# A change to a kernel

A Trainium2 kernel in raw Bass. Each change is traced through the code before it is run; then its result is given, and at the end why.

## The inputs

The reference program's inputs, by name, type and shape:

~~~text
x: float32 [4, 1024, 256]
ctx_1024: float32 [4, 77, 256]
_lenS2: int32 [4]
L0_attn_ln_w: float32 [256]
L0_attn_ln_b: float32 [256]
L0_attn_Wq: float32 [256, 256]
L0_attn_Wk: float32 [256, 256]
L0_attn_Wv: float32 [256, 512]
L0_attn_conv_q: float32 [256, 4]
L0_attn_conv_k: float32 [256, 4]
L0_attn_conv_v: float32 [512, 4]
L0_attn_Wb: float32 [256, 4]
L0_attn_Wa: float32 [256, 4]
L0_attn_A_log: float32 [4]
L0_attn_dt_bias: float32 [4]
L0_attn_Wg: float32 [256, 512]
L0_attn_norm_w: float32 [128]
L0_attn_Wo: float32 [512, 256]
L0_xattn_Wq: float32 [256, 1024]
L0_xattn_Wk: float32 [256, 1024]
L0_xattn_Wv: float32 [256, 1024]
L0_xattn_Wo: float32 [1024, 256]
L0_xattn_q_norm_w: float32 [64]
L0_xattn_k_norm_w: float32 [64]
L0_ffn_router_w: float32 [8, 256]
L0_ffn_gate_w: float32 [8, 256, 512]
L0_ffn_gate_b: float32 [8, 512]
L0_ffn_up_w: float32 [8, 256, 512]
L0_ffn_up_b: float32 [8, 512]
L0_ffn_down_w: float32 [8, 512, 256]
L0_ffn_down_b: float32 [8, 256]
~~~

## The kernel

This version passes the check below. Parts that the changes do not touch are left out, as marked.

~~~python
from contextlib import ExitStack, contextmanager
import numpy as np
import concourse.bass as bass
from concourse import mybir
P = 128
F32 = mybir.dt.float32
I32 = mybir.dt.int32
ALU = mybir.AluOpType
ACT = mybir.ActivationFunctionType
AX_X = mybir.AxisListType.X
BATCH, SEQ, D = 4, 1024, 256
KD = D // P
TILES = BATCH * SEQ // P
BLK = 4
BT = BLK * P
BLOCKS = TILES // BLK
H, HK, HV, TAPS = 4, 64, 128, 4
DK, DV = H * HK, H * HV
QKV = 2 * DK + DV
CHUNKS = SEQ // P
EPS = 1e-5
NORM_EPS = 1e-6
G_BETA, G_CUM, G_END, G_NEG, G_ALL = 0, H, 2 * H, 3 * H, 4 * H
GATES = 4 * H + 2
DECAY_FLOOR = -200.0
XH, XD, CTX = 16, 64, 77
XW = XH * XD
KC = CTX + CTX % 2
NE, FF = 8, 512
FK = FF // P
ENT = 4
FT = (TILES * P * 2) // P + NE - 1
REGION = TILES + 1
C_ID, C_LE, C_GT, C_GE, C_ONE = 0, P, 2 * P, 3 * P, 4 * P
HP = P // 2
# ... lines 36 to 39 left out
C_LT = C_BLK + 2
C_IOTA = C_LT + P
C_COL = C_IOTA + P
# ... lines 43 to 56 left out
        at = C_LEV + n * HP // 2
        c[:, at:at + HP // 2] = (r // (2 * s) == k[:, :HP // 2] // s) & (r % (2 * s) >= s)
    one, other = np.arange(256) // 16, np.arange(256) % 16
# ... lines 60 to 72 left out
def stage_semaphores(nc):
    taken = []
    def sem(name):
        taken.append(nc.alloc_semaphore(name=name))
        return taken[-1]
    yield sem
    nc.clear_and_free_semaphores(taken)
    nc.all_engine_barrier()
def project_stage(nc, a, s):
    with ExitStack() as ctx:
        sb = lambda n, shape: ctx.enter_context(nc.sbuf_tensor(n, shape, F32))
        bank = lambda n: ctx.enter_context(nc.psum_tensor(n, [P, 512], F32))
        sem = ctx.enter_context(stage_semaphores(nc))
# ... lines 86 to 89 left out
        con = s["con"]
# ... lines 91 to 97 left out
        eps = sb("eps1", [P, 2])
# ... lines 99 to 109 left out
        ss = sb("ss1", [P, BLK, 2 * H])
# ... lines 111 to 124 left out
        weights_in = sem("weights_in")
# ... lines 126 to 132 left out
        sd_done = sem("sd_done")
# ... lines 134 to 149 left out
        sq_done = sem("sq_done")
        ss_done = sem("ss_done")
        norm_sd = sem("norm_sd")
        norm_r = sem("norm_r")
        scaled = sem("scaled")
# ... lines 155 to 171 left out
        block = ctx.enter_context(nc.Block())
# ... lines 173 to 234 left out
        def _(pool):
            nc.gpsimd.memset(eps[:, 0:1], EPS).then_inc(consts_set, 1)
            nc.gpsimd.memset(eps[:, 1:2], NORM_EPS).then_inc(consts_set, 1)
            nc.gpsimd.memset(conv_in[0][:, :, 0:TAPS - 1], 0.0).then_inc(consts_set, 1)
            def squares(i):
                for b in range(2):
                    n = i * 2 + b
                    for k in range(2):
                        pool.wait_ge(tok_taken[0], n * (NCT // 2) + k + 1)
                        pool.wait_ge(tok_taken[1], n * (NCT // 2) + k + 1)
                        pool.wait_ge(ss_done, n)
                        part = tok[b][:, :, k * DK:(k + 1) * DK]
                        nc.gpsimd.tensor_tensor(sq[:, :, k * DK:(k + 1) * DK], part, part, ALU.mult
                                                ).then_inc(sq_done, 1)
                    if b == 0:
                        pool.wait_ge(proj_taken[0], n * (NCT // 2) + NCT // 2)
                        pool.wait_ge(proj_taken[1], n * (NCT // 2) + NCT // 2)
                        pool.wait_ge(conv_done, n * NCT)
                        ones = con[:, C_ONE:C_ONE + TAPS - 1].unsqueeze(1).broadcast_to([P, NCT, TAPS - 1])
                        nc.gpsimd.tensor_tensor(conv_in[1][:, :, 0:TAPS - 1], conv_in[0][:, :, BT:BT + TAPS - 1],
                                                ones, ALU.mult).then_inc(hist_set, 1)
                    pool.wait_ge(norm_r, n * 2 + 2)
                    v = view_heads(tok[b], 0, 2 * H, HK)
                    nc.gpsimd.tensor_tensor(v, v, rn[:].unsqueeze(3).broadcast_to([P, BLK, 2 * H, HK]),
                                            ALU.mult).then_inc(scaled, 1)
            pairs(pool, squares)
# ... lines 261 to 430 left out
        def _(dve):
# ... lines 432 to 502 left out
            def blocks(i):
                for b in range(2):
# ... lines 505 to 535 left out
                    nc.vector.reciprocal(rn[:], rn[:]).then_inc(norm_r, 1)
# ... lines 537 to 539 left out
                    logits_out(n + 1)
            pairs(dve, blocks)
            gates_end()
# ... lines 543 to 549 stand in the diff
        sp.dma_start(rows[HP * k:HP * k + HP], s["cum"].rearrange("(n t r) j -> n r t j", t=2, r=2)[tile, k].unsqueeze(0)
                     .broadcast_to([HP, 2, P])).then_inc(landed, 16)
    sp.dma_start(step[:], s["step"].rearrange("(n k) j -> n k j", k=H)[tile].unsqueeze(0).broadcast_to([P, H, P])
                 ).then_inc(landed, 16)
    sp.dma_start(keys[:], s["qkvg"][tile, :, 0:2 * DK]).then_inc(landed, 16)
def delta_stage(nc, a, s):
    with ExitStack() as ctx:
        sb = lambda n, shape: ctx.enter_context(nc.sbuf_tensor(n, shape, F32))
        sem = ctx.enter_context(stage_semaphores(nc))
        G, R, HALF = range(BATCH), range(2), range(2)
        per = lambda n, shape: [sb(f"{n}{b}", shape) for b in G]
        turn = lambda n, shape: [per(f"{n}{k}_", shape) for k in range(2)]
        con = s["con"]
# ... lines 563 to 574 stand in the diff
        Z = per("Z", [P, H, HP // 2])
        Z6 = U
        N16 = sb("N16", [P, LANE + B0])
        X16 = sb("X16", [P, LANE + B0])
        XT16 = sb("XT16", [P, LANE])
# ... lines 580 to 589 stand in the diff
        w = per("w", [P, H, P])
        u = per("u", [P, H, P])
        S = per("S", [P, 2, HV])
        ssum = per("ssum", [P, H])
        stats = per("stats2_", [P, 6])
        mv = per("mv2_", [P, 2])
        rstd = per("rstd2_", [P, 1])
# ... lines 597 to 602 stand in the diff
        B = [AB[k][:, 512:1024] for k in R]
        weights_in = sem("weights_in2")
        v_in = [sem(f"v_in{b}") for b in G]
        gx_in = [sem(f"gx_in{b}") for b in G]
        x1_out = [sem(f"x1_out{b}") for b in G]
        lane_out, n_in, img_set, u_out, t_out, u_in, t_in = [
            sem(f"d_{n}") for n in "lane_out n_in img_set u_out t_out u_in t_in".split()]
        names = ("set_up base_step base_done diag_done qkg_done ke_done late_done E_done qkT_done qkT_sb kk_half kk_done pk_done "
                 "qq_half qq_done pq_done z_done z_sb y_done y_sb x_done x_sb uf_sb "
                 "z6_done z6_sb y6_done u12_sb ks_done w_done u_done u_sb o_done s_done sq_done rs_sd rs_done "
                 "og_done ogT_done ogT_sb wo_done x_sum st_done mv_done sd_done r_done sh_done x1_done").split()
        (set_up, base_step, base_done, diag_done, qkg_done, ke_done, late_done, E_done, qkT_done, qkT_sb, kk_half, kk_done, pk_done,
         qq_half, qq_done, pq_done, z_done, z_sb, y_done, y_sb, x_done, x_sb, uf_sb,
# ... lines 616 to 621 stand in the diff
        half = lambda k: slice(HP * k, HP * k + HP)
        at = lambda c, b: c * BATCH + b + 1
        LEVS, SLOTS = (4, 5), 16
# ... lines 625 to 628 left out
        X_AT = {7: (4, G), 10: (5, FIRST), 11: (5, SECOND)}
        Z6_AT, Y6_AT = {12: FIRST, 13: SECOND}, {14: FIRST, 15: SECOND}
        flat = lambda t: t[:].rearrange("p k j -> p (k j)")
# ... lines 632 to 638 stand in the diff
                    due = [(k, n, n % 2, b) for k, n, b in sorted(due, reverse=True) if 0 <= n < CHUNKS]
                    for d in due:
                        tail(*d)
                    if 0 <= c + 1 < CHUNKS:
# ... lines 643 to 648 stand in the diff
                    if rest and 0 <= c + 2 < CHUNKS:
                        rest(f, c + 2)
        @block.sync
        def _(sp):
            sp.dma_start(w_o[:], a["L0_attn_Wo"].rearrange("(h p) n -> p h n", p=P)).then_inc(weights_in, 16)
            sp.dma_start(norm_w[:], a["L0_attn_norm_w"].rearrange("(p a) -> p a", a=1)).then_inc(weights_in, 16)
# ... lines 655 to 671 left out
            def inverses_out(c, k):
# ... lines 673 to 678 left out
                for n in range(NB):
                    part, lo = slice(n * B0, (n + 1) * B0), n % (NB // 2) * B0
# ... lines 681 to 695 left out
            def new(f, c, par):
# ... lines 697 to 713 left out
            def tail(f, c, par, b):
                if c + 1 == CHUNKS:
                    return
                if f == 1:
                    sp.wait_ge(w_done, at(c, b))
                    load_values(b, c + 1)
# ... lines 720 to 726 stand in the diff
                pool.wait_ge(qk_in[b], c * 80 + 80)
                if c:
                    pool.wait_ge(pq_done, at(c, b) - BATCH)
# ... lines 730 to 753 left out
            def new(f, c, par):
# ... lines 755 to 761 left out
            def tail(f, c, par, b):
# ... lines 763 to 766 left out
            nc.gpsimd.memset(eps[:], EPS).then_inc(set_up, 1)
            for t in (U_all, T_all):
                nc.gpsimd.memset(t[:], 0.0).then_inc(set_up, 1)
            for b in G:
                nc.gpsimd.memset(S[b][:], 0.0).then_inc(set_up, 1)
                for k in R:
# ... lines 773 to 779 stand in the diff
        def _(pe):
            def products(c, w, free, crossed, done):
                def round_of(pair, k):
                    for t in range(2):
                        for b, r in ((pair[0], k), (pair[1], 1 - k)):
                            rows = half(r)
# ... lines 786 to 794 left out
            def new(f, c, par):
# ... lines 796 to 810 left out
            def ready(f, c, par):
# ... lines 812 to 924 left out
            def tail(f, c, par, b):
# ... lines 926 to 930 left out
                    outputs(c, par, b)
                if f == 6:
                    gated_turned(c, b)
# ... lines 934 to 940 stand in the diff
                if f in (1, 2):
                    for b in (FIRST, SECOND)[f - 1]:
                        act.wait_ge(qkT_done, at(c, b))
                        if c:
                            act.wait_ge(qkg_done, at(c - 1, b))
                        nc.scalar.activation(flat(qkT[b]), M[b][:], ACT.Copy).then_inc(qkT_sb, 1)
            def ready(f, c, par):
# ... lines 948 to 962 left out
                if f in Y6_AT:
                    for b in Y6_AT[f]:
                        act.wait_ge(y6_done, at(c, b))
                        nc.scalar.activation(UF[par][b][0:HP, :, HP:P],
                                             M[b][0:HP, 0:4 * HP].rearrange("p (k j) -> p k j", k=H), ACT.Copy,
                                             scale=-1.0).then_inc(u12_sb, 1)
# ... lines 969 to 988 left out
            def normed(c, b):
                act.wait_ge(sh_done, at(c, b))
                nc.scalar.activation(x1t[b][:], x1t[b][:], ACT.Identity, bias=shift[b][:, 0:1],
                                     scale=rstd[b][:, 0:1]).then_inc(x1_done, 1)
            def tail(f, c, par, b):
# ... lines 994 to 997 left out
                if f == 6:
                    gated_out(c, b)
                if f == 8:
# ... lines 1001 to 1007 stand in the diff
                dve.wait_ge(qk_in[b], c * 80 + 80)
                dve.wait_ge(diag_done, at(c, b))
                nc.vector.tensor_tensor_scan(flat(E[b]), flat(step[b]), flat(E[b]), 0.0, ALU.mult, ALU.add
                                             ).then_inc(E_done, 1)
            steps = [0]
# ... lines 1013 to 1031 left out
            def each(v, m, left, right):
                shape = [P, m, m, m]
                for q in range(B0 // (2 * m)):
                    last = nc.vector.tensor_tensor(
                        v[:, q], left[:, q].unsqueeze(2).broadcast_to(shape),
                        right[:, q].rearrange("p j k -> p k j").unsqueeze(1).broadcast_to(shape), ALU.mult)
                return last
# ... lines 1039 to 1050 left out
            def new(f, c, par):
# ... lines 1052 to 1056 left out
            def rest(f, c):
# ... lines 1058 to 1139 left out
            def tail(f, c, par, b):
# ... lines 1141 to 1145 left out
                    residual(c, b)
                if f == 9:
                    norm_terms(c, b)
# ... lines 1149 to 1362 stand in the diff
        bank = lambda n: ctx.enter_context(nc.psum_tensor(n, [P, 512], F32))
        sem = ctx.enter_context(stage_semaphores(nc))
        T, R = range(BLK), range(2)
        XJ = XW // P
        KEYS = XH * CTX
        KCH = (KEYS + P - 1) // P
        SB_J = ((0, 3), (3, 6), (6, 8))
        TR_C = ((0, 4), (4, 8), (8, KCH))
# ... lines 1371 to 1373 left out
        con = s["con"]
        late, last = s["late"][:], s["last"][:]
        QN, XN, WN, VN = XJ * BT, KD * BT, KD * XW, KCH * D
        w_q = last[:, QN:QN + WN].rearrange("p (c n) -> p c n", c=KD)
        w_r = sb("w_r", [P, KD, NE])
        eps = sb("eps4", [P, 2])
        xq = late[:, 2 * QN + XN:2 * QN + XN + BLK * D].rearrange("p (t d) -> p t d", t=BLK)
        xr = sb("xr4", [P, BLK, D])
        kT = two("kT4_", [P, XJ, 2, KC])
        vw = [last[:, QN + WN:QN + WN + VN].rearrange("p (c d) -> p c d", d=D), sb("vw4_1", [P, KCH, D])]
        madd = two("madd4_", [P, CTX])
# ... lines 1385 to 1387 left out
        ss = sb("ss4", [P, BT])
# ... lines 1389 to 1421 left out
        Q, X, O = bank("xQ"), bank("xX"), bank("xO")
# ... lines 1423 to 1430 left out
        block = ctx.enter_context(nc.Block())
# ... lines 1432 to 1987 left out
def expert_stage(nc, a, s):
    with ExitStack() as ctx:
        sb = lambda n, shape, dt=F32: ctx.enter_context(nc.sbuf_tensor(n, shape, dt))
        bank = lambda n: ctx.enter_context(nc.psum_tensor(n, [P, 512], F32))
        sem = ctx.enter_context(stage_semaphores(nc))
        R, Q, W = range(4), range(2), range(8)
# ... lines 1994 to 1996 left out
        rows = [sb(f"rows6_{q}", [P, ENT]) for q in W]
# ... lines 1998 to 2016 left out
        block = ctx.enter_context(nc.Block())
# ... lines 2018 to 2021 left out
        def _(sp):
            for j in range(FT):
                q = j % 8
                if j >= 8:
                    sp.wait_ge(o_done, j - 7)
                r = sp.value_load(tile_r[0:1, j:j + 1], min_val=0, max_val=NE * REGION - 1)
                sp.dma_start(rows[q][:], lists[bass.ds(r, 1)].rearrange("n p c -> (n p) c")).then_inc(rows_in[q], 16)
# ... lines 2029 to 2188 left out
def final_stage(nc, a, s, out):
    with ExitStack() as ctx:
        sb = lambda n, shape, dt=F32: ctx.enter_context(nc.sbuf_tensor(n, shape, dt))
        sem = ctx.enter_context(stage_semaphores(nc))
        N, T = range(BLOCKS), range(BLK)
# ... lines 2194 to 2200 left out
        eps = sb("eps7", [P, 1])
        y_in = sems("y_in")
        set_up, st_done, mv_done, sd_done, r_done, sh_done, z_sum, z_done, z_out = [
            sem(f"f_{n}") for n in "set_up st_done mv_done sd_done r_done sh_done z_sum z_done z_out".split()]
        y_v = s["y"][0:2 * TILES].rearrange("(k n t) p d -> k n p t d", k=2, t=BLK)
        out_v = out.rearrange("b (c t p) d -> (b c) p t d", p=P, t=BLK)
        block = ctx.enter_context(nc.Block())
        @block.sync
        def _(sp):
            for n in N:
                if n >= 4:
                    sp.wait_ge(z_sum, n - 3)
                for k in range(2):
                    sp.dma_start(y[n % 4][:, k], y_v[k, n]).then_inc(y_in[n], 16)
            sp.wait_ge(z_out, 16 * BLOCKS)
        @block.gpsimd
        def _(pool):
            nc.gpsimd.memset(eps[:], EPS).then_inc(set_up, 1)
        @block.scalar
        def _(act):
            act.wait_ge(set_up, 1)
            def finish(n):
                act.wait_ge(sh_done, n + 1)
                for t in T:
                    last = nc.scalar.activation(z[n][:, t, :], z[n][:, t, :], ACT.Identity, bias=shift[n][:, t:t + 1],
                                                scale=rstd[n][:, t:t + 1])
                last.then_inc(z_done, 1)
                act.wait_ge(z_done, n + 1)
                act.dma_start(out_v[n], z[n][:]).then_inc(z_out, 16)
            for n in N:
                act.wait_ge(mv_done, n + 1)
                nc.scalar.activation(rstd[n][:], mv[n][:, :, 1], ACT.Sqrt, bias=eps[:, 0:1]).then_inc(sd_done, 1)
                if n:
                    finish(n - 1)
            finish(BLOCKS - 1)
        @block.vector
        def _(dve):
            def norm_terms(n):
                dve.wait_ge(sd_done, n + 1)
                nc.vector.reciprocal(rstd[n][:], rstd[n][:]).then_inc(r_done, 1)
                dve.wait_ge(r_done, n + 1)
                nc.vector.scalar_tensor_tensor(shift[n][:], mv[n][:, :, 0], -1.0, rstd[n][:], ALU.mult, ALU.mult
                                               ).then_inc(sh_done, 1)
            for n in N:
                dve.wait_ge(y_in[n], 32)
                nc.vector.tensor_tensor(z[n][:], y[n % 4][:, 0], y[n % 4][:, 1], ALU.add).then_inc(z_sum, 1)
                dve.wait_ge(z_sum, n + 1)
                for t in T:
                    nc.vector.bn_stats(stats[n][:, t, :], z[n][:, t, :]).then_inc(st_done, 1)
                dve.wait_ge(st_done, n * BLK + BLK)
                for t in T:
                    ag = nc.vector.bn_aggr(mv[n][:, t, :], stats[n][:, t, :])
                ag.then_inc(mv_done, 1)
                if n:
                    norm_terms(n - 1)
            norm_terms(BLOCKS - 1)
def build(nc, a, out):
# ... lines 2258 to 2273 left out
    with ExitStack() as kept, stage_semaphores(nc) as sem:
        sb = lambda n, shape, dt=F32: kept.enter_context(nc.sbuf_tensor(n, shape, dt))
        s["con"] = sb("con", [P, C_N])
# ... lines 2277 to 2288 stand in the diff
            s["late"] = ex("late", [P, NE * FK * D + NE * D])
            s["w_d"] = s["late"][:, 0:NE * FK * D].rearrange("p (e k d) -> p e k d", e=NE, k=FK)
            s["b_d"] = s["late"][:, NE * FK * D:NE * FK * D + NE * D].rearrange("p (e d) -> p e d", e=NE)
# ... lines 2292 to 2316 left out
~~~

## The check

Each version is built for the chip and then run in the instruction-level simulator with its race detector on. The run must end, and the outputs must be finite and agree with the reference within bounds. A version can fail by a data race, a semaphore race, a deadlock, NaN or inf, wrong values, a read of memory that it has not written, or a refusal by the build. The simulator fills memory that was never written with NaN and refuses most reads of bytes that still belong to an earlier tile. The race detector takes semaphore waits and drains, with what follows from them, as order. Queue order serves between TensorE's matmuls and transposes, except in the row-tile case below; on another engine it does not order a compute instruction's write after an earlier compute instruction's read, whatever the distance. It also counts as data races, when nothing orders them, two engines on one PSUM bank and 32-partition quadrant, reads included; two matmuls from different row tiles of one tiling mode into one bank and quadrant; and two Pool instructions in which different Q7 cores both read or both write the same 16 partitions, the cores being counted from each operand's start partition. A wait on an engine's compute instruction covers its earlier compute instructions. Most reads of SBUF or PSUM bytes last written under another tensor's name are refused, padding included.

## Change 1, to the kernel above

~~~diff
--- before.py
+++ after.py
@@ -543,7 +543,7 @@
 def first_scores(sp, s):
     tables, rows, steps, keys, landed = s["first"]
     for b in range(BATCH):
-        load_scores(sp, s, b * CHUNKS, tables[b], rows[b], steps[b], keys[b], landed[b])
+        load_scores(sp, s, b * CHUNKS, tables[b], rows[:, b], steps[:, b * H:(b + 1) * H], keys[:, b], landed[b])
 def load_scores(sp, s, tile, table, rows, step, keys, landed):
     sp.dma_start(table[:], s["gb"][tile]).then_inc(landed, 16)
     for k in range(2):
@@ -563,12 +563,13 @@
         w_o = sb("w_o", [P, H, D])
         norm_w = sb("norm_w", [P, 1])
         eps = sb("eps2", [P, 1])
-        gbt, grow, step, qk, qk_in = s["first"]
-        E = per("E", [P, H, P])
-        qkT = per("qkT", [P, 4, P])
         UNITS, B0 = BATCH * H, 16
         NB, LANE = P // B0, B0 * B0
         of_batch = lambda t: [t[:, b * H:(b + 1) * H, :] for b in G]
+        gbt, grow_all, step_all, qk_all, qk_in = s["first"]
+        grow, qk, step = [grow_all[:, b] for b in G], [qk_all[:, b] for b in G], of_batch(step_all)
+        E_all, qkT_all = sb("E", [P, UNITS, P]), sb("qkT", [P, UNITS, P])
+        E, qkT = of_batch(E_all), of_batch(qkT_all)
         PK_all = [sb(f"PK{k}_", [P, UNITS, P]) for k in range(2)]
         U_all, T_all = sb("U", [P, UNITS, HP]), sb("T", [P, UNITS, HP])
         PK, U, T = [of_batch(t) for t in PK_all], of_batch(U_all), of_batch(T_all)
@@ -580,10 +581,13 @@
         V16 = sb("V16", [P, B0 * B0 * B0 // 8])
         W16 = sb("W16", [P, HP])
         late = turn("late", [P, 2])
-        qkgT = turn("qkgT", [P, 4, P])
-        PQ = turn("PQ", [P, H, P])
-        UF = turn("UF", [P, H, P])
-        ke = turn("ke", [P, DK])
+        ROW = UNITS * P
+        even = sb("even", [P, 4 * ROW])
+        even_part = lambda k: of_batch(even[:, k * ROW:(k + 1) * ROW].rearrange("p (u j) -> p u j", j=P))
+        qkgT = [even_part(0), per("qkgT1_", [P, 4, P])]
+        PQ = [even_part(1), per("PQ1_", [P, H, P])]
+        UF = [even_part(2), per("UF1_", [P, H, P])]
+        ke = [[even[:, 3 * ROW + b * DK:3 * ROW + (b + 1) * DK] for b in G], per("ke1_", [P, DK])]
         vb = per("vb", [P, DV])
         gt = per("gt", [P, DV])
         xr = per("xr", [P, D])
@@ -597,6 +601,28 @@
         shift = per("shift2_", [P, 1])
         x1t = per("x1t", [P, D])
         og, ogT = w, u
+        XJ, PAIRS = XW // P, XW // P // 2
+        cx = grow_all[:].rearrange("p b k j -> p b (k j)")
+        w_k = qk_all[:].rearrange("p b n -> p (b n)").rearrange("p (k n) -> p k n", k=KD)
+        w_v = step_all[:].rearrange("p u j -> p (u j)").rearrange("p (k n) -> p k n", k=KD)
+        xw_o = E_all[:].rearrange("p u j -> p (u j)").rearrange("p (k n) -> p k n", k=XJ)
+        cxT = U_all[:].rearrange("p u j -> p (u j)")[:, 0:KD * BATCH * CTX].rearrange("p (k b j) -> p k b j", k=KD, b=BATCH)
+        k_sq = T_all[:].rearrange("p u j -> p (u j)")
+        k_sb = [PK_all[b // 2][:].rearrange("p u j -> p (u j)")[:, b % 2 * XW:(b % 2 + 1) * XW] for b in G]
+        v_some = qkT_all[:].rearrange("p u j -> p (u j)")
+        v_rest = sb("vT3", [P, 2 * BATCH * CTX])
+        vT = [(v_some[:, j * BATCH * CTX:(j + 1) * BATCH * CTX] if j < XJ - 2 else
+               v_rest[:, (j - XJ + 2) * BATCH * CTX:(j - XJ + 3) * BATCH * CTX]) for j in range(XJ)]
+        vw = [even[:, k * 2 * ROW:(k + 1) * 2 * ROW].rearrange("p (h d) -> p h d", d=D) for k in R]
+        kT = [t[:].rearrange("p b n -> p (b n)")[:, 0:XJ * 2 * KC].rearrange("p (j r c) -> p j r c", j=XJ, r=2)
+              for t in (qk_all, step_all)]
+        ss = per("ss3_", [P, XH])
+        nw = sb("xnw", [P, 2])
+        ctx_len = ctx.enter_context(nc.sbuf_tensor("ctx_len", [P, BATCH], I32))
+        len_f = sb("len_f", [P, BATCH])
+        valid = sb("valid", [P, BATCH])
+        madd = sb("madd3", [P, BATCH, CTX])
+        blank = sb("blank3", [P, NE * REGION, ENT])
         M = [ctx.enter_context(nc.psum_tensor(f"psM{b}", [P, 512], F32)) for b in G]
         AB = [ctx.enter_context(nc.psum_tensor(f"psAB{k}", [P, 1024], F32)) for k in R]
         A = [AB[k][:, 0:512] for k in R]
@@ -616,6 +642,14 @@
          z6_done, z6_sb, y6_done, u12_sb, ks_done, w_done, u_done, u_sb, o_done, s_done, sq_done, rs_sd, rs_done,
          og_done, ogT_done, ogT_sb, wo_done, x_sum, st_done, mv_done, sd_done, r_done, sh_done, x1_done) = [
             sem(f"d_{n}") for n in names]
+        (cx_in, cw_in, wv_in, nw_done, cxT_done, cxT_sb, k_done, vT_done, k_out, ksq_done, ss_done, ksd_done, kr_done, rm_done,
+         len_done, valid_done, m_half, madd_done, k_scaled, kT_set, kT_done, kT_sb, vT_sb, vw_done, vw_low, vw_high,
+         madd_out, blank_out, blank_set) = [
+            sem(f"c_{n}") for n in
+            ("cx_in cw_in wv_in nw_done cxT_done cxT_sb k_done vT_done k_out ksq_done ss_done ksd_done kr_done rm_done "
+             "len_done valid_done m_half madd_done k_scaled kT_set kT_done kT_sb vT_sb vw_done vw_low vw_high "
+             "madd_out blank_out blank_set").split()]
+        kT_out, vw_out = [sem(f"c_kT_out{k}") for k in R], [sem(f"c_vw_out{k}") for k in R]
         block = ctx.enter_context(nc.Block())
         head = lambda slot: 2 * (slot % 2) + slot // 2
         ident = con[:, C_ID:C_ID + P]
@@ -632,7 +666,17 @@
         lanes, image = s["lanes"], s["image"]
         def left(t, lev):
             return t.rearrange("p k (m w j) -> p k m w j", w=2, j=2 ** lev)[:, :, :, 0, :]
-        def run(new, ready, tail, after=None, rest=None):
+        KEYS_AT = {1: 0, 3: 1, 5: 2, 7: 3}
+        VALUES_AT = {2: (0, 1), 4: (2, 3), 6: (4, 5), 8: (6, 7)}
+        VT_AT = {3: (0, 1), 5: (2, 3), 7: (4, 5), 9: (6, 7)}
+        SUMS_AT, ROOTS_AT, SCALED_AT = {2: 0, 4: 1, 6: 2, 8: 3}, {3: 0, 5: 1, 7: 2, 9: 3}, {4: 0, 6: 1, 8: 2, 10: 3}
+        TURNED_AT = {9: 0, 10: 1, 11: 2, 12: 3}
+        VW_AT = {9: (0,), 10: (1,), 11: (2,), 12: (3,), 13: (4, 5), 14: (6, 7), 15: (8, 9), 16: (10, 11), 17: (12, 13),
+                 18: (14, 15)}
+        VW_OUT_AT = {12: 0, 14: 1, 16: 2, 18: 3}
+        vw_banks = lambda t: (M[2], M[3]) if t < PAIRS or t % 2 else (M[0], M[1])
+        whole = at(CHUNKS - 1, BATCH - 1)
+        def run(new, ready, tail, after=None, rest=None, context=None):
             for c in range(-2, CHUNKS + 1):
                 for f in range(SLOTS):
                     due = [((f - 4 * b) % SLOTS, c - (f < 4 * b), b) for b in G]
@@ -643,6 +687,8 @@
                         ready(f, c + 1, (c + 1) % 2)
                     if 0 <= c + 2 < CHUNKS:
                         new(f, c + 2, c % 2)
+                    if context and c >= CHUNKS - 2:
+                        context((c - CHUNKS + 1) * SLOTS + f)
                     for d in due:
                         if after:
                             after(*d)
@@ -720,7 +766,44 @@
                 if f == 8:
                     sp.wait_ge(x_sum, at(c, b))
                     load_gates(b, c + 1)
-            run(new, lambda f, c, par: None, tail)
+            def context(k):
+                if k == 3 - SLOTS:
+                    for b in G:
+                        sp.wait_ge(qkg_done, at(CHUNKS - 1, b))
+                        sp.wait_ge(ke_done, at(CHUNKS - 1, b))
+                    sp.wait_ge(qkT_done, whole)
+                    sp.wait_ge(E_done, whole)
+                    sp.wait_ge(pq_done, whole)
+                    sp.dma_start(cx[0:CTX], a["ctx_1024"].rearrange("b p d -> p b d")).then_inc(cx_in, 16)
+                    sp.dma_start(w_k, a["L0_xattn_Wk"].rearrange("(k p) n -> p k n", p=P)).then_inc(cw_in, 16)
+                    sp.dma_start(ctx_len[:], a["_lenS2"].rearrange("(a b) -> a b", a=1).broadcast_to([P, BATCH])
+                                 ).then_inc(cw_in, 16)
+                    for k, n in enumerate((a["L0_xattn_q_norm_w"], a["L0_xattn_k_norm_w"])):
+                        for r in R:
+                            sp.dma_start(nw[r * XD:(r + 1) * XD, k:k + 1], n.rearrange("(p a) -> p a", a=1)
+                                         ).then_inc(cw_in, 16)
+                    sp.dma_start(w_v, a["L0_xattn_Wv"].rearrange("(k p) n -> p k n", p=P)).then_inc(wv_in, 16)
+                    sp.dma_start(xw_o, a["L0_xattn_Wo"].rearrange("(k p) n -> p k n", p=P)).then_inc(wv_in, 16)
+                if k == 2:
+                    sp.wait_ge(madd_done, 1)
+                    sp.dma_start(s["madd"].rearrange("b p c -> p b c"), madd[:]).then_inc(madd_out, 16)
+                    sp.wait_ge(blank_set, 3)
+                    sp.dma_start(s["list"].rearrange("(p n) c -> p n c", p=P), blank[:]).then_inc(blank_out, 16)
+                if k in TURNED_AT:
+                    b = TURNED_AT[k]
+                    sp.wait_ge(kT_sb, 2 * b + 2)
+                    sp.dma_start(s["kT"][b], kT[b % 2]).then_inc(kT_out[b % 2], 16)
+                if k in VW_OUT_AT:
+                    b = VW_OUT_AT[k]
+                    sp.wait_ge(vw_low, PAIRS * (b + 1))
+                    sp.wait_ge(vw_high, PAIRS * (b + 1))
+                    sp.dma_start(s["vw"][b].rearrange("(h k) d -> k h d", k=CTX), vw[b % 2][0:CTX]).then_inc(vw_out[b % 2], 16)
+            run(new, lambda f, c, par: None, tail, context=context)
+            sp.wait_ge(madd_out, 16)
+            sp.wait_ge(blank_out, 16)
+            for k in R:
+                sp.wait_ge(kT_out[k], 32)
+                sp.wait_ge(vw_out[k], 32)
         @block.gpsimd
         def _(pool):
             def diagonal(c, b):
@@ -773,7 +856,18 @@
                     nc.gpsimd.memset(UF[k][b][:], 0.0).then_inc(set_up, 1)
             for b in G:
                 key_ends(0, b, 0)
-            run(new, lambda f, c, par: None, tail)
+            def context(k):
+                if k == 0:
+                    nc.gpsimd.memset(blank[:], 0.0).then_inc(blank_set, 1)
+                    pool.wait_ge(blank_set, 1)
+                    nc.gpsimd.tensor_scalar(blank[:, :, 1], con[:, C_COL:C_COL + 1].broadcast_to([P, NE * REGION]),
+                                            float(2 * TILES * P), None, ALU.add).then_inc(blank_set, 1)
+                    nc.gpsimd.tensor_scalar(blank[:, :, 2], con[:, C_COL:C_COL + 1].broadcast_to([P, NE * REGION]), 0.0,
+                                            None, ALU.add).then_inc(blank_set, 1)
+                if k in (8, 9):
+                    pool.wait_ge(*((k_done, BATCH) if k == 8 else (vT_done, XJ)))
+                    nc.gpsimd.memset(kT[k - 8], 0.0).then_inc(kT_set, 1)
+            run(new, lambda f, c, par: None, tail, context=context)
             for b in G:
                 pool.wait_ge(x1_out[b], 16 * CHUNKS)
         @block.tensor
@@ -934,7 +1028,66 @@
             def after(f, c, par, b):
                 if f == 6:
                     projected(c, b)
-            run(new, ready, tail, after)
+            def keys(b):
+                pe.wait_ge(*((k_out, 2 * b) if b else (cxT_sb, 2)))
+                for h in R:
+                    for c in range(KD):
+                        mm = pe.matmul(M[h][0:CTX, :], cxT[:, c, b, :], w_k[:, c, h * 512:(h + 1) * 512],
+                                       start=c == 0, stop=c == KD - 1)
+                mm.then_inc(k_done, 1)
+            def values(j):
+                if j >= 2:
+                    pe.wait_ge(vT_sb, j - 1)
+                for c in range(KD):
+                    mm = pe.matmul(M[2 + j % 2][:, 0:BATCH * CTX], w_v[:, c, j * P:(j + 1) * P],
+                                   cxT[:, c].rearrange("p b k -> p (b k)"), start=c == 0, stop=c == KD - 1)
+                mm.then_inc(vT_done, 1)
+            def keys_turned(b):
+                pe.wait_ge(k_scaled, b + 1)
+                pe.wait_ge(*((kT_sb, 2 * b) if b else (k_out, 2 * BATCH)))
+                for j in range(XJ):
+                    mm = pe.transpose(M[j // 4][:, (j % 4) * P:(j % 4) * P + CTX],
+                                      k_sb[b][0:CTX, j * P:(j + 1) * P], con[0:CTX, C_ID:C_ID + CTX])
+                mm.then_inc(kT_done, 1)
+            def values_out(t):
+                b, m = divmod(t, PAIRS)
+                if t == 0:
+                    pe.wait_ge(vT_sb, XJ)
+                elif t == PAIRS:
+                    pe.wait_ge(kT_sb, 2 * BATCH)
+                else:
+                    pe.wait_ge(vw_low, t if t < PAIRS else t - 1)
+                    pe.wait_ge(vw_high, t if t < PAIRS else t - 1)
+                for k in R:
+                    j = 2 * m + k
+                    for r in R:
+                        mm = pe.matmul(vw_banks(t)[r][0:CTX, k * D:(k + 1) * D],
+                                       vT[j][r * XD:(r + 1) * XD, b * CTX:(b + 1) * CTX], xw_o[r * XD:(r + 1) * XD, j, :],
+                                       start=True, stop=True)
+                mm.then_inc(vw_done, 1)
+            def context(k):
+                if k == 0:
+                    pe.wait_ge(cx_in, 16)
+                    pe.wait_ge(u12_sb, whole)
+                    for b in G:
+                        for c in range(KD):
+                            lo = ((b % 2) * KD + c) * P
+                            mm = pe.transpose(M[b // 2][:, lo:lo + CTX], cx[0:CTX, b, c * P:(c + 1) * P],
+                                              con[0:CTX, C_ID:C_ID + CTX])
+                        if b % 2:
+                            mm.then_inc(cxT_done, 1)
+                    pe.wait_ge(cw_in, 16 * 6)
+                if k in KEYS_AT:
+                    keys(KEYS_AT[k])
+                if k == 2:
+                    pe.wait_ge(wv_in, 32)
+                for j in VALUES_AT.get(k, ()):
+                    values(j)
+                if k in TURNED_AT:
+                    keys_turned(TURNED_AT[k])
+                for t in VW_AT.get(k, ()):
+                    values_out(t)
+            run(new, ready, tail, after, context=context)
         @block.scalar
         def _(act):
             def new(f, c, par):
@@ -1001,7 +1154,51 @@
                     deviations(c, b)
                 if f == 10:
                     normed(c, b)
-            run(new, ready, tail)
+            def context(k):
+                if k == 0:
+                    act.wait_ge(nw_done, 1)
+                    for h in R:
+                        act.wait_ge(cxT_done, h + 1)
+                        nc.scalar.activation(cxT[:, :, 2 * h:2 * h + 2].rearrange("p c b j -> p b c j"),
+                                             M[h][:].rearrange("p (b c j) -> p b c j", b=2, c=KD)[:, :, :, 0:CTX],
+                                             ACT.Copy).then_inc(cxT_sb, 1)
+                if k in KEYS_AT:
+                    b = KEYS_AT[k]
+                    act.wait_ge(k_done, b + 1)
+                    for h in R:
+                        nc.scalar.activation(k_sb[b][0:CTX, h * 512:(h + 1) * 512], M[h][0:CTX, :], ACT.Copy
+                                             ).then_inc(k_out, 1)
+                    act.wait_ge(k_out, 2 * b + 2)
+                    if b:
+                        act.wait_ge(ss_done, b)
+                    nc.scalar.activation(k_sq[0:CTX, :], k_sb[b][0:CTX, :], ACT.Square).then_inc(ksq_done, 1)
+                if k in ROOTS_AT:
+                    b = ROOTS_AT[k]
+                    act.wait_ge(ss_done, b + 1)
+                    nc.scalar.activation(ss[b][0:CTX, :], ss[b][0:CTX, :], ACT.Sqrt, bias=eps[0:CTX, 0:1], scale=1.0 / XD
+                                         ).then_inc(ksd_done, 1)
+                if k in TURNED_AT:
+                    b = TURNED_AT[k]
+                    act.wait_ge(kT_done, b + 1)
+                    act.wait_ge(kT_set, 2)
+                    if b >= 2:
+                        act.wait_ge(kT_out[b % 2], 16)
+                    for h in R:
+                        for r in R:
+                            rows = slice(r * XD, (r + 1) * XD)
+                            y = nc.scalar.activation(kT[b % 2][rows, 4 * h:4 * h + 4, r, 0:CTX],
+                                                     M[h][rows, :].rearrange("p (c j) -> p c j", c=4)[:, :, 0:CTX],
+                                                     ACT.Copy, scale=nw[rows, 0:1])
+                        y.then_inc(kT_sb, 1)
+                for t in VW_AT.get(k, ()):
+                    b, m = divmod(t, PAIRS)
+                    act.wait_ge(vw_done, t + 1)
+                    if b >= 2 and m == 0:
+                        act.wait_ge(vw_out[b % 2], 16)
+                    nc.scalar.activation(vw[b % 2][0:CTX, 4 * m:4 * m + 3:2, :],
+                                         vw_banks(t)[0][0:CTX, :].rearrange("p (k d) -> p k d", d=D), ACT.Copy
+                                         ).then_inc(vw_low, 1)
+            run(new, ready, tail, context=context)
         @block.vector
         def _(dve):
             def decays(c, b):
@@ -1149,214 +1346,47 @@
             def after(f, c, par, b):
                 if f == 3:
                     gated(c, b)
-            run(new, ready, tail, after, rest)
-def context_stage(nc, a, s):
-    with ExitStack() as ctx:
-        sb = lambda n, shape: ctx.enter_context(nc.sbuf_tensor(n, shape, F32))
-        bank = lambda n: ctx.enter_context(nc.psum_tensor(n, [P, 512], F32))
-        sem = ctx.enter_context(stage_semaphores(nc))
-        XJ = XW // P
-        G = range(BATCH)
-        per = lambda n, shape: [sb(f"{n}{b}", shape) for b in G]
-        con = s["con"]
-        w_k = sb("xw_k", [P, KD, XW])
-        w_v = sb("xw_v", [P, KD, XW])
-        w_o = sb("xw_o", [P, XJ, D])
-        nw = sb("xnw", [P, 2])
-        eps = sb("eps3", [P, 1])
-        cx = sb("cx", [P, BATCH, D])
-        cxT = sb("cxT", [P, KD, BATCH, CTX])
-        k_sb = per("k_sb", [P, XW])
-        k_sq = sb("k_sq", [P, XW])
-        vT = sb("vT3", [P, XJ, BATCH, CTX])
-        vw = per("vw3_", [P, XH, D])
-        ss = per("ss3_", [P, XH])
-        kT = per("kT3_", [P, XJ, 2, KC])
-        ctx_len = ctx.enter_context(nc.sbuf_tensor("ctx_len", [P, BATCH], I32))
-        len_f = sb("len_f", [P, BATCH])
-        valid = sb("valid", [P, BATCH])
-        madd = sb("madd3", [P, BATCH, CTX])
-        blank = sb("blank3", [P, NE * REGION, ENT])
-        ps_c = [bank(f"ps_c{h}") for h in range(2)]
-        ps_k = [bank(f"ps_k{h}") for h in range(2)]
-        ps_v = [bank(f"ps_v{h}") for h in range(2)]
-        ps_kT = [bank(f"ps_kT{h}") for h in range(2)]
-        (ctx_in, weights_in, wv_in, set_up, nw_done, cxT_done, cxT_sb, k_done, vT_done, k_out, sq_done, ss_done,
-         sd_done, r_done, rm_done, len_done, valid_done, m_half, madd_done, k_scaled, kT_done, kT_sb, vT_sb,
-         vw_done, vw_low, vw_high, stored, blank_set) = [
-            sem(f"c_{n}") for n in
-            ("ctx_in weights_in wv_in set_up nw_done cxT_done cxT_sb k_done vT_done k_out sq_done ss_done sd_done "
-             "r_done rm_done len_done valid_done m_half madd_done k_scaled kT_done kT_sb vT_sb vw_done vw_low vw_high "
-             "stored blank_set").split()]
-        block = ctx.enter_context(nc.Block())
-        PAIRS = XJ // 2
-        def vw_banks(b, m):
-            return (ps_c, ps_v)[(b * PAIRS + m) % 2]
-        @block.sync
-        def _(sp):
-            sp.dma_start(cx[0:CTX], a["ctx_1024"].rearrange("b p d -> p b d")).then_inc(ctx_in, 16)
-            sp.dma_start(w_k[:], a["L0_xattn_Wk"].rearrange("(k p) n -> p k n", p=P)).then_inc(weights_in, 16)
-            sp.dma_start(ctx_len[:], a["_lenS2"].rearrange("(a b) -> a b", a=1).broadcast_to([P, BATCH])
-                         ).then_inc(weights_in, 16)
-            for k, w in enumerate((a["L0_xattn_q_norm_w"], a["L0_xattn_k_norm_w"])):
-                for r in range(2):
-                    sp.dma_start(nw[r * XD:(r + 1) * XD, k:k + 1], w.rearrange("(p a) -> p a", a=1)
-                                 ).then_inc(weights_in, 16)
-            sp.dma_start(w_v[:], a["L0_xattn_Wv"].rearrange("(k p) n -> p k n", p=P)).then_inc(wv_in, 16)
-            sp.dma_start(w_o[:], a["L0_xattn_Wo"].rearrange("(k p) n -> p k n", p=P)).then_inc(wv_in, 16)
-            sp.wait_ge(madd_done, 1)
-            sp.dma_start(s["madd"].rearrange("b p c -> p b c"), madd[:]).then_inc(stored, 16)
-            sp.wait_ge(blank_set, 3)
-            sp.dma_start(s["list"].rearrange("(p n) c -> p n c", p=P), blank[:]).then_inc(stored, 16)
-            for b in G:
-                sp.wait_ge(kT_sb, 2 * b + 2)
-                sp.dma_start(s["kT"][b], kT[b][:]).then_inc(stored, 16)
-                sp.wait_ge(vw_low, PAIRS * (b + 1))
-                sp.wait_ge(vw_high, PAIRS * (b + 1))
-                sp.dma_start(s["vw"][b].rearrange("(h k) d -> k h d", k=CTX), vw[b][0:CTX]).then_inc(stored, 16)
-            sp.wait_ge(stored, 16 * (2 + 2 * BATCH))
-        @block.gpsimd
-        def _(pool):
-            nc.gpsimd.memset(eps[:], EPS).then_inc(set_up, 1)
-            for b in G:
-                nc.gpsimd.memset(kT[b][:], 0.0).then_inc(set_up, 1)
-            nc.gpsimd.memset(blank[:], 0.0).then_inc(blank_set, 1)
-            pool.wait_ge(blank_set, 1)
-            nc.gpsimd.tensor_scalar(blank[:, :, 1], con[:, C_COL:C_COL + 1].broadcast_to([P, NE * REGION]),
-                                    float(2 * TILES * P), None, ALU.add).then_inc(blank_set, 1)
-            nc.gpsimd.tensor_scalar(blank[:, :, 2], con[:, C_COL:C_COL + 1].broadcast_to([P, NE * REGION]), 0.0, None,
-                                    ALU.add).then_inc(blank_set, 1)
-        @block.tensor
-        def _(pe):
-            pe.wait_ge(ctx_in, 16)
-            for b in G:
-                for c in range(KD):
-                    lo = ((b % 2) * KD + c) * P
-                    mm = pe.transpose(ps_c[b // 2][:, lo:lo + CTX], cx[0:CTX, b, c * P:(c + 1) * P],
-                                      con[0:CTX, C_ID:C_ID + CTX])
-                if b % 2:
-                    mm.then_inc(cxT_done, 1)
-            pe.wait_ge(weights_in, 16 * 6)
-            pe.wait_ge(cxT_sb, 2)
-            def values(j):
-                if j >= 2:
-                    pe.wait_ge(vT_sb, j - 1)
-                for c in range(KD):
-                    mm = pe.matmul(ps_v[j % 2][:, 0:BATCH * CTX], w_v[:, c, j * P:(j + 1) * P],
-                                   cxT[:, c].rearrange("p b k -> p (b k)"), start=c == 0, stop=c == KD - 1)
-                mm.then_inc(vT_done, 1)
-            def keys_turned(b):
-                pe.wait_ge(k_scaled, b + 1)
-                if b:
-                    pe.wait_ge(kT_sb, 2 * b)
-                for j in range(XJ):
-                    mm = pe.transpose(ps_kT[j // 4][:, (j % 4) * P:(j % 4) * P + CTX],
-                                      k_sb[b][0:CTX, j * P:(j + 1) * P], con[0:CTX, C_ID:C_ID + CTX])
-                mm.then_inc(kT_done, 1)
-            def values_out(b, m):
-                turn = b * PAIRS + m
-                if turn >= 2:
-                    pe.wait_ge(vw_low, turn - 1)
-                    pe.wait_ge(vw_high, turn - 1)
-                for k in range(2):
-                    j = 2 * m + k
-                    for r in range(2):
-                        mm = pe.matmul(vw_banks(b, m)[r][0:CTX, k * D:(k + 1) * D],
-                                       vT[r * XD:(r + 1) * XD, j, b, :], w_o[r * XD:(r + 1) * XD, j, :],
-                                       start=True, stop=True)
-                mm.then_inc(vw_done, 1)
-            for b in G:
-                if b:
-                    pe.wait_ge(k_out, 2 * b)
-                for h in range(2):
-                    for c in range(KD):
-                        mm = pe.matmul(ps_k[h][0:CTX, :], cxT[:, c, b, :], w_k[:, c, h * 512:(h + 1) * 512],
-                                       start=c == 0, stop=c == KD - 1)
-                mm.then_inc(k_done, 1)
-                if b == 0:
-                    pe.wait_ge(wv_in, 32)
-                values(2 * b)
-                values(2 * b + 1)
-            pe.wait_ge(vT_sb, XJ)
-            for b in G:
-                keys_turned(b)
-                for m in range(PAIRS):
-                    values_out(b, m)
-        @block.scalar
-        def _(act):
-            act.wait_ge(set_up, 1 + BATCH)
-            act.wait_ge(nw_done, 1)
-            for h in range(2):
-                act.wait_ge(cxT_done, h + 1)
-                nc.scalar.activation(cxT[:, :, 2 * h:2 * h + 2].rearrange("p c b j -> p b c j"),
-                                     ps_c[h][:].rearrange("p (b c j) -> p b c j", b=2, c=KD)[:, :, :, 0:CTX],
-                                     ACT.Copy).then_inc(cxT_sb, 1)
-            for b in G:
-                act.wait_ge(k_done, b + 1)
-                for h in range(2):
-                    nc.scalar.activation(k_sb[b][0:CTX, h * 512:(h + 1) * 512], ps_k[h][0:CTX, :], ACT.Copy
-                                         ).then_inc(k_out, 1)
-                act.wait_ge(k_out, 2 * b + 2)
-                if b:
-                    act.wait_ge(ss_done, b)
-                nc.scalar.activation(k_sq[0:CTX, :], k_sb[b][0:CTX, :], ACT.Square).then_inc(sq_done, 1)
-            for b in G:
-                act.wait_ge(ss_done, b + 1)
-                nc.scalar.activation(ss[b][0:CTX, :], ss[b][0:CTX, :], ACT.Sqrt, bias=eps[0:CTX, 0:1], scale=1.0 / XD
-                                     ).then_inc(sd_done, 1)
-            for b in G:
-                act.wait_ge(kT_done, b + 1)
-                for h in range(2):
-                    for r in range(2):
-                        rows = slice(r * XD, (r + 1) * XD)
-                        y = nc.scalar.activation(kT[b][rows, 4 * h:4 * h + 4, r, 0:CTX],
-                                                 ps_kT[h][rows, :].rearrange("p (c j) -> p c j", c=4)[:, :, 0:CTX],
-                                                 ACT.Copy, scale=nw[rows, 0:1])
-                    y.then_inc(kT_sb, 1)
-                for m in range(PAIRS):
-                    act.wait_ge(vw_done, b * PAIRS + m + 1)
-                    nc.scalar.activation(vw[b][0:CTX, 4 * m:4 * m + 3:2, :],
-                                         vw_banks(b, m)[0][0:CTX, :].rearrange("p (k d) -> p k d", d=D), ACT.Copy
-                                         ).then_inc(vw_low, 1)
-        @block.vector
-        def _(dve):
-            dve.wait_ge(weights_in, 16 * 6)
-            nc.vector.tensor_tensor(nw[:, 0:1], nw[:, 0:1], nw[:, 1:2], ALU.mult).then_inc(nw_done, 1)
-            nc.vector.tensor_scalar(len_f[:], ctx_len[:], 1.0, None, ALU.mult).then_inc(len_done, 1)
-            dve.wait_ge(len_done, 1)
-            nc.vector.tensor_tensor(valid[:], con[:, C_COL:C_COL + 1].broadcast_to([P, BATCH]), len_f[:], ALU.is_lt
-                                    ).then_inc(valid_done, 1)
-            for b in G:
-                nc.vector.tensor_scalar(madd[:, b], con[:, C_IOTA:C_IOTA + CTX], len_f[:, b:b + 1], None, ALU.is_lt
-                                        ).then_inc(m_half, 1)
-            dve.wait_ge(m_half, BATCH)
-            nc.vector.tensor_scalar(madd[:], madd[:], -1.0, 1e30, ALU.add, ALU.mult).then_inc(madd_done, 1)
-            dve.wait_ge(valid_done, 1)
-            def scaled(b):
-                dve.wait_ge(sd_done, b + 1)
-                nc.vector.reciprocal(ss[b][0:CTX, :], ss[b][0:CTX, :]).then_inc(r_done, 1)
-                dve.wait_ge(r_done, b + 1)
-                nc.vector.tensor_scalar(ss[b][0:CTX, :], ss[b][0:CTX, :], valid[0:CTX, b:b + 1], None, ALU.mult
-                                        ).then_inc(rm_done, 1)
-                dve.wait_ge(rm_done, b + 1)
-                v = k_sb[b][0:CTX, :].rearrange("p (h d) -> p h d", d=XD)
-                nc.vector.tensor_tensor(v, v, ss[b][0:CTX, :].unsqueeze(2).broadcast_to([CTX, XH, XD]), ALU.mult
-                                        ).then_inc(k_scaled, 1)
-            for b in G:
-                for j in (2 * b, 2 * b + 1):
+            def context(k):
+                if k == -2:
+                    dve.wait_ge(cw_in, 16 * 6)
+                    nc.vector.tensor_tensor(nw[:, 0:1], nw[:, 0:1], nw[:, 1:2], ALU.mult).then_inc(nw_done, 1)
+                    nc.vector.tensor_scalar(len_f[:], ctx_len[:], 1.0, None, ALU.mult).then_inc(len_done, 1)
+                    dve.wait_ge(len_done, 1)
+                    nc.vector.tensor_tensor(valid[:], con[:, C_COL:C_COL + 1].broadcast_to([P, BATCH]), len_f[:], ALU.is_lt
+                                            ).then_inc(valid_done, 1)
+                    for b in G:
+                        nc.vector.tensor_scalar(madd[:, b], con[:, C_IOTA:C_IOTA + CTX], len_f[:, b:b + 1], None, ALU.is_lt
+                                                ).then_inc(m_half, 1)
+                    dve.wait_ge(m_half, BATCH)
+                    nc.vector.tensor_scalar(madd[:], madd[:], -1.0, 1e30, ALU.add, ALU.mult).then_inc(madd_done, 1)
+                    dve.wait_ge(valid_done, 1)
+                for j in VT_AT.get(k, ()):
                     dve.wait_ge(vT_done, j + 1)
-                    nc.vector.tensor_copy(vT[:, j].rearrange("p b k -> p (b k)"), ps_v[j % 2][:, 0:BATCH * CTX]
-                                          ).then_inc(vT_sb, 1)
-                dve.wait_ge(sq_done, b + 1)
-                nc.vector.tensor_reduce(ss[b][0:CTX, :], k_sq[0:CTX, :].rearrange("p (h d) -> p h d", d=XD), AX_X,
-                                        ALU.add).then_inc(ss_done, 1)
-            for b in G:
-                scaled(b)
-                for m in range(PAIRS):
-                    dve.wait_ge(vw_done, b * PAIRS + m + 1)
-                    nc.vector.tensor_copy(vw[b][0:CTX, 4 * m + 1:4 * m + 4:2, :],
-                                          vw_banks(b, m)[1][0:CTX, :].rearrange("p (k d) -> p k d", d=D)
-                                          ).then_inc(vw_high, 1)
+                    nc.vector.tensor_copy(vT[j], M[2 + j % 2][:, 0:BATCH * CTX]).then_inc(vT_sb, 1)
+                if k in SUMS_AT:
+                    b = SUMS_AT[k]
+                    dve.wait_ge(ksq_done, b + 1)
+                    nc.vector.tensor_reduce(ss[b][0:CTX, :], k_sq[0:CTX, :].rearrange("p (h d) -> p h d", d=XD), AX_X,
+                                            ALU.add).then_inc(ss_done, 1)
+                if k in SCALED_AT:
+                    b = SCALED_AT[k]
+                    dve.wait_ge(ksd_done, b + 1)
+                    nc.vector.reciprocal(ss[b][0:CTX, :], ss[b][0:CTX, :]).then_inc(kr_done, 1)
+                    dve.wait_ge(kr_done, b + 1)
+                    nc.vector.tensor_scalar(ss[b][0:CTX, :], ss[b][0:CTX, :], valid[0:CTX, b:b + 1], None, ALU.mult
+                                            ).then_inc(rm_done, 1)
+                    dve.wait_ge(rm_done, b + 1)
+                    v = k_sb[b][0:CTX, :].rearrange("p (h d) -> p h d", d=XD)
+                    nc.vector.tensor_tensor(v, v, ss[b][0:CTX, :].unsqueeze(2).broadcast_to([CTX, XH, XD]), ALU.mult
+                                            ).then_inc(k_scaled, 1)
+                for t in VW_AT.get(k, ()):
+                    b, m = divmod(t, PAIRS)
+                    dve.wait_ge(vw_done, t + 1)
+                    if b >= 2 and m == 0:
+                        dve.wait_ge(vw_out[b % 2], 16)
+                    nc.vector.tensor_copy(vw[b % 2][0:CTX, 4 * m + 1:4 * m + 4:2, :],
+                                          vw_banks(t)[1][0:CTX, :].rearrange("p (k d) -> p k d", d=D)).then_inc(vw_high, 1)
+            run(new, ready, tail, after, rest, context)
 def cross_stage(nc, a, s):
     with ExitStack() as ctx:
         sb = lambda n, shape: ctx.enter_context(nc.sbuf_tensor(n, shape, F32))
@@ -2277,12 +2307,12 @@
         s["tile_e"] = sb("tile_e", [P, FT], I32)
         s["tile_r"] = sb("tile_r", [P, FT], I32)
         with ExitStack() as first:
-            each = lambda n, shape: [first.enter_context(nc.sbuf_tensor(f"{n}{b}", shape, F32)) for b in range(BATCH)]
-            s["first"] = (each("gbt", [P, GATES]), each("grow", [P, 2, P]), each("step", [P, H, P]),
-                          each("qk", [P, 2 * DK]), [sem(f"qk_in{b}") for b in range(BATCH)])
+            one = lambda n, shape: first.enter_context(nc.sbuf_tensor(n, shape, F32))
+            s["first"] = ([one(f"gbt{b}", [P, GATES]) for b in range(BATCH)], one("grows", [P, BATCH, 2, P]),
+                          one("steps", [P, BATCH * H, P]), one("qks", [P, BATCH, 2 * DK]),
+                          [sem(f"qk_in{b}") for b in range(BATCH)])
             project_stage(nc, a, s)
             delta_stage(nc, a, s)
-        context_stage(nc, a, s)
         with ExitStack() as experts:
             ex = lambda n, shape, dt=F32: experts.enter_context(nc.sbuf_tensor(n, shape, dt))
             s["w_gu"] = ex("w_gu", [P, NE, KD, 2 * FF])
~~~

### Trace

1. Hunks, in order.
 - `first_scores`: passes slices of three merged tensors.
 - `delta_stage` buffers: `grow/step/qk/E/qkT` become slices of `*_all`. Parity 0 of `qkgT/PQ/UF/ke` moves into `even`.
 - Aliases: `cx, w_k, w_v, xw_o, cxT, k_sq, k_sb, vT, vw, kT`; new `v_rest, ss, nw, ctx_len, len_f, valid, madd, blank`.
 - Semaphores: 29 `c_` names, plus `kT_out` and `vw_out`, two each.
 - Tables `KEYS_AT`..`VW_OUT_AT`, `vw_banks`, `whole`; `run` gains `context`.
 - SP, Pool, PE, ACT and DVE each gain a `context`; PSUM use is M[0..3].
 - `context_stage` is removed; `build` allocates the merged tensors.

2. Shapes. `qk_all` holds 4*512 = 2048 = KD*XW. `step_all` 16*128 = 2048 = KD*XW. `E_all` 2048 = XJ*D = 8*256. `grow_all` gives 256 = D per batch. `cxT` takes 2*4*77 = 616 of U's 1024. `k_sq` 1024 = XW. Each `PK_all` holds two `k_sb` of 1024. `v_some` takes 6*308 = 1848 of 2048 and `v_rest` 616. `vw[k]` 4096 = 2*ROW. `kT` 8*2*78 = 1248 of 2048. All fit, and each alias keeps its tensor's name, so the stale-name rule is not met.

3. Space. Additions are 2464 + 256 + 8 + 16 + 32 + 1232 + 4224 = 8232 bytes per partition. Merging changes no other total. The printed delta tensors come to about 174 KiB, so about 182 KiB with these. The Trainium skill's SBUF page gives about 208 KiB usable. The size of `con` is in lines left out, so the total cannot be formed; the printed part leaves about 26 KiB. The 33 new semaphores beside roughly 70 stay under the 256 on the core, of which some are reserved.

4. Time base. `k = (c - 7)*16 + f`: c=6 gives -16..-1, c=7 gives 0..15, c=8 gives 16..31. `new` for chunk 7 runs at c=5, `ready` at c=6, and its tails at c=7 and 8. Chunk 6's last tails (b=3) end at c=7, f=11.

5. Does SP overwrite live inputs at k=-13? It waits `qkg_done`, `ke_done`, `qkT_done`, `E_done` and `pq_done` for chunk 7. The scan reads `step` and writes `E`, ending in `E_done`. Pool's `diagonal` rewrites E after `pq_done` of the chunk before, so `pq_done` is the mark of E's last use. `qk` feeds the transposes and the key ends, both waited. The reads of `grow` are in lines left out; the `qkg_done` wait covers the product built from it.

6. Can SP block there for ever? Its later duties are gates and values of following chunks. At c=6, f=4 it loads chunk 6 gates for b=3, which that tail uses around c=7. Values for chunk 7, b=1 come at c=6, f=5, for a tail starting at c=7, f=4. ACT's `new` waits `qkg_done, at(c - 1, b)` at f=1,2, so in steady state chunk 7's scaled keys are due by c=6, f=2, before the SP wait at f=3. The slot of `key_ends` is in lines left out. However, a qk reload for chunk c+1 must precede `new(c+1)` at f=1, so the key ends of chunk c cannot trail far behind either. No printed cycle appears.

7. DVE at k=-2 waits `cw_in` 96: w_k, ctx_len and four `nw` loads are six DMAs, 96. `wv_in` 32 is two. Each wait is for the full sum.

8. PE at k=0 waits `cx_in`, then `u12_sb, whole` (32). ACT increments `u12_sb` after reading M[b] at f=14,15 of c=6. So is M free? Its chunk 7 readers have finished. Whether a tail uses M is in lines left out; the printed uses of M lie in `new` and `ready`. The `u12_sb` wait also follows all y6 matmuls, PE's last reads of U shown, so ACT's `cxT` write after `cxT_done` is ordered.

9. Keys. `keys(0)` waits `cxT_sb` 2, and `keys(b)` waits `k_out` 2b; b=3 at k=7 waits 6. ACT copies into PK after `k_done`, behind every earlier PE read of PK. `k_sq` in T is rewritten only after `ss_done, b`: ACT k=3 needs 1, set by DVE at k=2. SUMS, ROOTS, SCALED for b=0 fall at k=2, 3, 4; for b=3 at k=8, 9, 10. `k_scaled` 4 precedes the turn at k=12.

10. Values. `values(j)` uses M[2+j%2] and waits `vT_sb` j-1: j=2 at k=4 waits 1 (DVE k=3), j=7 at k=8 waits 6 (DVE k=7). `vT` overwrites qkT. PE's reads precede `vT_done`; the reads ending in `qkg_done` come through SP, `wv_in` and PE.

11. kT over its own weights is suspicious: `kT[0]` lies on `w_k`, `kT[1]` on `w_v`. Pool waits `k_done` 4 before the first memset and `vT_done` 8 before the second. PE issues keys(3) at k=7 and values(7) at k=8, so both memsets follow the last weight read. ACT waits `kT_set` 2. For b=2 it waits `kT_out[0]` 16, whose DMA SP issues at k=9. Column 77 stays zero.

12. `even` reuse is the boldest step: t=0 at k=9 writes columns 0..1023, parity-0 qkgT of batches 0 and 1, whose chunk 6 tails ended by k=3. t=1 at k=10 writes batches 2 and 3. Batch 3 is then at tail slot (10-12)%16 = 14, past `outputs`, which stands before the f=6 turn. t=2, 3 cover parity-0 PQ at k=11, 12; t=4 to 7 cover UF and ke from k=13. ACT and DVE wait `vw_done`, increments of later PE matmuls. The Trainium skill's tensor page says MATMULs complete in program order, so earlier reads are covered.

13. Banks of `values_out`: t=0..3 on M[2],M[3]; t=4 on M[0],M[1] after `kT_sb` 8; t=5 back on M[2],M[3] after counts 4, so t=3 is evacuated; t=6 waits 5, so t=4 is evacuated; t=15 waits 14, covering t=13. ACT reads the first bank and DVE the second. Row tile r=0 writes only the first and r=1 only the second, so no bank takes two row tiles at once. t=0 waits `vT_sb` 8, meeting DVE's VT slot k=9; DVE performs that before its own t=0 wait, so no cycle.

14. Output reuse. t=8 (k=15) waits `vw_out[0]` 16, issued at k=12 after counts 4. t=12 (k=17) waits `vw_out[1]` 16, issued at k=14 after counts 8. The final DMA at k=18 needs counts 16, met by t=15 there. SP ends with waits 32 on each parity, and on madd and blank, before semaphores are cleared.

15. Remaining instructions. Pool's `blank` steps wait on its memset; SP waits 3. The memsets of kT touch SBUF only. `eps` is the delta stage's EPS memset, the constant formerly in `eps3`. ACT waits `nw_done` before scaling. `flat` and `load_scores` index with `[:]`, which slices accept as they did for `PK` and `U`. For the kT memsets, the removed stage's `set_up` wait is replaced by `kT_set`.

16. Weighing: no printed line gives a race, shortage or cycle. The riskiest new access is writing `vw` into `even` while chunk 6 tails remain, closed by `vw_done` after those PE reads. Residual doubt lies in the hidden slot of `key_ends` and hidden uses of M in tails. The forecast is a pass.

Verdict before the run: it passes the check (chance of passing: 75 in 100).

### Result

The version passed the check.

## Why change 1 passed

A near version failed with a semaphore race:

~~~text
SemaphoreRace: Activation (I-7796) waits for semaphore $197 c_kT_out >= 16, which can be met by SP (I-2453) (incremented it to 16) and also by SP (I-2455) (incremented it to 32): on hardware the wait may pass after either.
~~~

From that version to this one:

~~~diff
--- before.py
+++ after.py
@@ -645,9 +645,10 @@
         (cx_in, cw_in, wv_in, nw_done, cxT_done, cxT_sb, k_done, vT_done, k_out, ksq_done, ss_done, ksd_done, kr_done, rm_done,
          len_done, valid_done, m_half, madd_done, k_scaled, kT_set, kT_done, kT_sb, vT_sb, vw_done, vw_low, vw_high,
-         kT_out, vw_out, madd_out, blank_out, blank_set) = [
+         madd_out, blank_out, blank_set) = [
             sem(f"c_{n}") for n in
             ("cx_in cw_in wv_in nw_done cxT_done cxT_sb k_done vT_done k_out ksq_done ss_done ksd_done kr_done rm_done "
              "len_done valid_done m_half madd_done k_scaled kT_set kT_done kT_sb vT_sb vw_done vw_low vw_high "
-             "kT_out vw_out madd_out blank_out blank_set").split()]
+             "madd_out blank_out blank_set").split()]
+        kT_out, vw_out = [sem(f"c_kT_out{k}") for k in R], [sem(f"c_vw_out{k}") for k in R]
         block = ctx.enter_context(nc.Block())
         head = lambda slot: 2 * (slot % 2) + slot // 2
@@ -792,15 +793,16 @@
                     b = TURNED_AT[k]
                     sp.wait_ge(kT_sb, 2 * b + 2)
-                    sp.dma_start(s["kT"][b], kT[b % 2]).then_inc(kT_out, 16)
+                    sp.dma_start(s["kT"][b], kT[b % 2]).then_inc(kT_out[b % 2], 16)
                 if k in VW_OUT_AT:
                     b = VW_OUT_AT[k]
                     sp.wait_ge(vw_low, PAIRS * (b + 1))
                     sp.wait_ge(vw_high, PAIRS * (b + 1))
-                    sp.dma_start(s["vw"][b].rearrange("(h k) d -> k h d", k=CTX), vw[b % 2][0:CTX]).then_inc(vw_out, 16)
+                    sp.dma_start(s["vw"][b].rearrange("(h k) d -> k h d", k=CTX), vw[b % 2][0:CTX]).then_inc(vw_out[b % 2], 16)
             run(new, lambda f, c, par: None, tail, context=context)
             sp.wait_ge(madd_out, 16)
             sp.wait_ge(blank_out, 16)
-            sp.wait_ge(kT_out, 16 * BATCH)
-            sp.wait_ge(vw_out, 16 * BATCH)
+            for k in R:
+                sp.wait_ge(kT_out[k], 32)
+                sp.wait_ge(vw_out[k], 32)
         @block.gpsimd
         def _(pool):
@@ -1181,5 +1183,5 @@
                     act.wait_ge(kT_set, 2)
                     if b >= 2:
-                        act.wait_ge(kT_out, 16 * (b - 1))
+                        act.wait_ge(kT_out[b % 2], 16)
                     for h in R:
                         for r in R:
@@ -1193,5 +1195,5 @@
                     act.wait_ge(vw_done, t + 1)
                     if b >= 2 and m == 0:
-                        act.wait_ge(vw_out, 16 * (b - 1))
+                        act.wait_ge(vw_out[b % 2], 16)
                     nc.scalar.activation(vw[b % 2][0:CTX, 4 * m:4 * m + 3:2, :],
                                          vw_banks(t)[0][0:CTX, :].rearrange("p (k d) -> p k d", d=D), ACT.Copy
@@ -1382,5 +1384,5 @@
                     dve.wait_ge(vw_done, t + 1)
                     if b >= 2 and m == 0:
-                        dve.wait_ge(vw_out, 16 * (b - 1))
+                        dve.wait_ge(vw_out[b % 2], 16)
                     nc.vector.tensor_copy(vw[b % 2][0:CTX, 4 * m + 1:4 * m + 4:2, :],
                                           vw_banks(t)[1][0:CTX, :].rearrange("p (k d) -> p k d", d=D)).then_inc(vw_high, 1)
~~~

The place most likely to break is the reuse of the two-deep buffers `kT[b % 2]` and `vw[b % 2]`. ACT refills `kT[0]` for b=2 only after the store of b=0 has read it. SP issues the b=0 store at k=9 and the b=1 store at k=10, and nothing makes the second wait for the first to end.

The near version counted both stores on one `kT_out`. Its `act.wait_ge(kT_out, 16 * (b - 1))` asked for 16 at b=2, and the message says that I-2453 (to 16) or I-2455 (to 32) could meet it. The Trainium skill's DMA page gives the rule: two DMAs in flight on one semaphore can fill the count between them, so each in-flight slot needs its own.

Here `kT_out[b % 2]` parts them. On `kT_out[0]` the only other store is b=2; SP issues it after `sp.wait_ge(kT_sb, 2 * b + 2)`, 6, which ACT reaches only past its own wait for 16. `kT_out[1]` holds b=1 and b=3 likewise. `vw_out` changed the same way: the b=2 store needs `vw_low` and `vw_high` at 12, past both engines' waits. The near run's message names only `c_kT_out`; a failure on the shared `vw_out` is not run.

On a chip. No chip run of this version is shown, and a pass in the simulator leaves that open.

The trace in hindsight. Steps 11 and 14 checked that the waits precede reuse, but not that one store alone can meet each; that is the point the near version failed on.

Step 3 is false at "Merging changes no other total": part 3 of `even` takes ROW = 2048 floats, while the four `ke` slices use 1024, so 4096 bytes more are added, 12328 with the 8232. The printed delta tensors recount to about 172 KiB before the change and about 184 KiB after it, so the printed part leaves about 24 KiB, not 26.

Step 5 (`grow` readers), step 6 (slot of `key_ends`), step 8 (M in tails, PE's reads of U) and step 12 (place of `outputs`) rested on left-out lines. The pass settles these for the simulator's checks, and the unformed space total for the build.

To carry over. When a buffer is reused in turn and its stores share a semaphore, check for each wait on a partial count whether a later store can already be in flight before the counted stores have ended; one semaphore per buffer, with the next store held behind the waiter's own work, closes it.
